# A change to a kernel

A Trainium2 kernel in Tile for eight cores. Each change is traced through the code before it is run; then its result is given, and at the end why.

## The inputs

From the reference program:

~~~python
kernel_name = 'mk_audio_tower_d1_tok_aud1d512_r4_cd9c0c'
~~~

The reference program's inputs, by name, type and shape, before any split over the cores:

~~~text
x: bfloat16 [4, 20000]
L0_tok_W: bfloat16 [48, 128]
L0_tok_b: bfloat16 [128]
L0_tok_effective_scale: bfloat16 [1]
L0_attn_q_real: bfloat16 [128]
L0_attn_q_imag: bfloat16 [128]
L0_attn_k_real: bfloat16 [128]
L0_attn_k_imag: bfloat16 [128]
L0_attn_v_real: bfloat16 [128]
L0_attn_v_imag: bfloat16 [128]
L0_ffn_W_router: bfloat16 [128, 8]
L0_ffn_W1: bfloat16 [8, 128, 512]
L0_ffn_b1: bfloat16 [8, 512]
L0_ffn_W2: bfloat16 [8, 512, 128]
L0_ffn_b2: bfloat16 [8, 128]
~~~

## The kernel

This version passes the check below.

~~~python
import re
import numpy as np
import ml_dtypes
import concourse.bass as bass
from concourse import mybir
F32 = mybir.dt.float32
BF16 = mybir.dt.bfloat16
ALU = mybir.AluOpType
ACT = mybir.ActivationFunctionType
AX = mybir.AxisListType
P = 104
HALF = 416
NK = 832
D = 128
E = 8
EPS = 1e-5
ORDER = """
Q V0 qc0a V1 qc1 S01 vc0 S00 mx01 S11 S10 vc1 mx00 vc2 W1 hc3 S21 W1 mx11 S20 W1 mc0 mx10 NT0 W1 nc0a mx21 W1
T00 mc1 W1 mx20 ex00 T01 ex01 NT1 mc2 S31 nc1a NT2 PV0 mx31 nc2a T10 rec0 T11 ex10 ac0 S30 T20 ex11 bs0 x2_0
mx30 T21 ex20 PV1 ag0 ex21 mc3 ln0 NT3 rec1 PV2 nc3a sd0 ac1 rs0 XP0 bs1 T30 x2_1 xc0v T31 ag1 rec2 ex30 F00
ac2 lg0 ln1 F01 ra0 ex31 x2_2 bs2 rb0 sd1 rl00a ag2 rc0 PV3 rd0 rl01a XP1 re0 F02 xc1v G00 rs1 rf0 ln2 rec3
lg1 rg0 F03 rl02a cb0 ra1 G01 st00 sd2 rl03a ctp0 rb1 F10 ac3 G02 rc1 rs2 rl10a F04 st01 x2_3 XP2 bs3 rd1
rl04a G03 xc2v re1 F11 st02 ctc0 lg2 F05 ag3 rl11a rf1 ra2 G10 rg1 cb1 rl05a st03 bp0 F12 rb2 st10 G04 ln3
rl12a rc2 F06 ba0 G11 sd3 st04 rl06a F13 G05 st11 rd2 rl13a F07 re2 G12 st05 rs3 rl07a F20 rf2 XP3 st12 cb2
G06 rl20a xc3v F14 rg2 G13 st06 rl14a F21 G07 st13 rl21a F15 lg3 st07 G20 rl15a ra3 F22 G14 rb3 st20 rl22a F16
rc3 G21 st14 rd3 F23 rl16a re3 G15 st21 rl23a F17 rf3 ctp1 st15 cb3 G22 rl17a rg3 F30 st22 ctc1 G16 rl30a F24
bp1 st16 G23 rl24a ba1 F31 G17 st23 rl31a F25 G30 st17 rl25a F32 G24 st30 rl32a F26 G31 st24 rl26a F33 G25
st31 rl33a F27 ctp2 st25 G32 rl27a F34 ctc2 G26 st32 rl34a F35 bp2 st26 G33 rl35a ba2 F36 G27 st33 rl36a F37
G34 st27 rl37a ctp3 G35 st34 ctc3 G36 st35 bp3 G37 st36 ba3 st37
"""
def input_shard_spec():
    return {"x": (("core_a", "core_b"), None)}
def _consts():
    n = np.arange(128)
    th = 2 * np.pi * (np.outer(n, n) % 128) / 128
    c = np.cos(th) / np.sqrt(128)
    s = np.sin(th) / np.sqrt(128)
    return np.concatenate([c, s], axis=1).astype(ml_dtypes.bfloat16)
I32 = mybir.dt.int32
def bc(ap, n):
    return bass.AP(ap.tensor, ap.offset, [*ap.ap, [0, n]])
def bc_mid(ap, n):
    a = list(ap.ap)
    return bass.AP(ap.tensor, ap.offset, [a[0], [0, n], *a[1:]])
def kernel(tc, ins, outs):
    nc = tc.nc
    v, sc, te, gp = nc.vector, nc.scalar, nc.tensor, nc.gpsimd
    with (
        tc.sbuf_pool(name="w", bufs=1) as w,
        tc.sbuf_pool(name="work", bufs=2) as wk,
        tc.psum_pool(name="ph", bufs=2) as ph,
        tc.psum_pool(name="py", bufs=2) as py,
        tc.psum_pool(name="pa", bufs=4) as pa,
        tc.manual_schedule(),
    ):
        body(tc, nc, v, sc, te, gp, ins, outs[0], w, wk, ph, py, pa)
def body(tc, nc, v, sc, te, gp, ins, out, w, wk, ph, py, pa):
    x = ins["x"]
    fil_src = {nm: ins["L0_attn_" + nm][:].unsqueeze(1) for nm in
               ["q_real", "k_real", "v_real", "q_imag", "k_imag", "v_imag"]}
    ident = w.tile([128, 128], BF16, name="ident")
    gp.memset(ident[:], 0.0)
    gp.affine_select(out=ident[:], in_=ident[:], compare_op=ALU.not_equal, fill=1.0, base=0,
                     pattern=[[-1, 128]], channel_multiplier=1)
    xr = w.tile([P, 2, 120], BF16, name="xr")
    x_ap = x[:, :]
    nc.sync.dma_start(out=xr[:], in_=bass.AP(x_ap.tensor, x_ap.offset, [[96, P], [9984, 2], [1, 120]]))
    wa = w.tile([49, D], BF16, name="wa")
    sc.dma_start(out=wa[0:48, :], in_=ins["L0_tok_W"][:, :])
    nc.sync.dma_start(out=wa[48:49, :], in_=ins["L0_tok_b"][:].unsqueeze(0))
    cst = w.tile([128, 256], BF16, name="cst")
    cdr = nc.inline_tensor(_consts(), name="consts_k")
    sc.dma_start(out=cst[:], in_=cdr[:, :])
    cm, sm = cst[:, 0:128], cst[:, 128:256]
    es = w.tile([P, 1], BF16, name="es")
    gp.dma_start(out=es[:], in_=bass.AP(ins["L0_tok_effective_scale"][:].tensor, 0, [[0, P], [1, 1]]))
    filb = w.tile([128, 6], BF16, name="filb")
    for i, nm in enumerate(["q_real", "k_real", "v_real", "q_imag", "k_imag", "v_imag"]):
        eng = (nc.sync, nc.sync, gp, sc, nc.sync, gp)[i]
        eng.dma_start(out=filb[:, i : i + 1], in_=fil_src[nm])
    wr = w.tile([128, E], BF16, name="wr")
    gp.dma_start(out=wr[:], in_=ins["L0_ffn_W_router"][:, :])
    wrl = w.tile([128, E], BF16, name="wrl")
    wr_ap = ins["L0_ffn_W_router"][:, :]
    gp.dma_start(out=wrl[:], in_=bass.AP(wr_ap.tensor, 127 * E, [[0, 128], [1, E]]))
    b2 = w.tile([E, D], BF16, name="b2")
    gp.dma_start(out=b2[:], in_=ins["L0_ffn_b2"][:, :])
    w1 = w.tile([128, E, 512], BF16, name="w1")
    w1l = w.tile([127, E, 512], BF16, name="w1l")
    w2 = w.tile([128, E, 4, D], BF16, name="w2")
    w1_ap = ins["L0_ffn_W1"][:, :, :]
    nc.sync.dma_start(out=w1[127:128, :, :], in_=ins["L0_ffn_b1"][:, :].unsqueeze(0))
    for g in range(4):
        es_ = slice(2 * g, 2 * g + 2)
        nc.sync.dma_start(out=w1[0:127, es_, :], in_=w1_ap[es_, 0:127].rearrange("e c h -> c e h"))
        nc.sync.dma_start(
            out=w1l[:, es_, :],
            in_=bass.AP(w1_ap.tensor, 2 * g * 65536 + 127 * 512, [[0, 127], [65536, 2], [1, 512]]),
        )
    for g in range(4):
        es_ = slice(2 * g, 2 * g + 2)
        nc.sync.dma_start(
            out=w2[:, es_], in_=ins["L0_ffn_W2"][:, :, :][es_].rearrange("e (k p) c -> p e k c", p=128)
        )
    fz = w.tile([128, 512], BF16, name="fz")
    v.memset(fz[:], 0.0)
    pidv = v.partition_id() % 2
    segT = w.tile([49, NK], BF16, name="segT")
    v.memset(segT[:], 1.0)
    segS = w.tile([128, 896], BF16, name="segS")
    v.memset(segS[:], 0.0)
    bmat = w.tile([128, 128], BF16, name="bmat")
    v.memset(bmat[:], 0.0)
    wv = w.tile([128, D], BF16, name="wv")
    v.memset(wv[:], 0.0)
    vv = w.tile([128, 7, 132], BF16, name="vv")
    v.memset(vv[:, 0:6, 128:129], 1.0)
    v.memset(vv[:, 6, :], 0.0)
    v.memset(vv[0:64, 6, 128:129], 1.0)
    x2 = w.tile([P, 4, D], BF16, name="x2")
    gp.memset(segS[64:65, :], 1.0)
    zt = w.tile([P, 4, 128], BF16, name="zt")
    gp.memset(zt[:], 0.0)
    tie = w.tile([P, E], F32, name="tie")
    for e in range(E):
        gp.memset(tie[:, e : e + 1], e * 1e-6)
    epst = w.tile([P, 1], F32, name="epst")
    gp.memset(epst[:], EPS)
    wt = pa.tile([128, 512], F32, name="warm", tag="t")
    def warm(n, cols=512):
        for _ in range(n):
            te.matmul(wt[:, 0:cols], fz[:, 0:128], fz[:, 0:cols], start=True, stop=True)
    def filler(n):
        f = pa.tile([128, 512], F32, name="fillt", tag="t")
        for _ in range(n):
            te.matmul(f[:], fz[:, 0:128], fz[:], start=True, stop=True)
    warm(6)
    tt = w.tile([P, 6], F32, name="tt")
    sc.activation(tt[:, 0:1], es[:], ACT.Tanh)
    wsum = w.tile([49, 2], F32, name="wsum")
    wmu = w.tile([49, 2], BF16, name="wmu")
    wc = w.tile([49, D], BF16, name="wc")
    v.tensor_reduce(wsum[:, 0:1], wa[:], AX.X, ALU.add)
    v.tensor_scalar(wsum[:, 1:2], wsum[:, 0:1], 1.0 / D, None, ALU.mult)
    v.tensor_scalar(wc[:], wa[:], wsum[:, 1:2], None, ALU.subtract)
    for h in range(2):
        ps = ph.tile([48, HALF], BF16, name="pseg", tag="t")
        for j in range(4):
            te.transpose(ps[:, j * P : (j + 1) * P], xr[:, h, 24 * j : 24 * j + 48], ident[0:P, 0:P])
        if h == 0:
            v.tensor_copy(segT[0:48, 0:HALF], ps[:])
        else:
            sc.copy(segT[0:48, HALF:NK], ps[:])
    ps = py.tile([128, 49], BF16, name="pwt", tag="t")
    te.transpose(ps[:], wc[:], ident[0:49, 0:49])
    warm(1, 320)
    wct = w.tile([128, 49], BF16, name="wct")
    v.tensor_copy(wct[:], ps[:])
    v.tensor_copy(wmu[:, 0:1], wsum[:, 1:2])
    v.tensor_tensor(wmu[:, 1:2], wsum[:, 1:2], wmu[:, 0:1], ALU.subtract)
    v.tensor_tensor(tt[:, 1:2], tt[:, 0:1], tt[:, 0:1], ALU.mult)
    v.tensor_scalar(tt[:, 3:4], tt[:, 0:1], 0.0, 2.0, ALU.is_ge, ALU.mult)
    v.tensor_scalar(tt[:, 1:2], tt[:, 1:2], 1e-30, None, ALU.max)
    v.tensor_scalar(tt[:, 3:4], tt[:, 3:4], 1.0, None, ALU.subtract)
    v.reciprocal(tt[:, 2:3], tt[:, 1:2])
    zp = [ph.tile([P, 4, D], F32, name=f"zp{h}", tag="t") for h in range(2)]
    mp = pa.tile([P, 8, 2], F32, name="mp", tag="t")
    st = w.tile([P, 14, 8], F32, name="st")
    SS, U2, MEAN, VAR, EU, Y, A, S_, H, UN, TH, MM, R, RU = (st[:, i, :] for i in range(14))
    gm = w.tile([P, 3, 8], F32, name="gm")
    gown = w.tile([P, 3, 4], F32, name="gown")
    junk = w.tile([P, 4, D], BF16, name="junk")
    bn = w.tile([P, 4, 6], F32, name="bn")
    bq = w.tile([P, 4, 2], F32, name="bq")
    for h in range(2):
        for j in range(4):
            i = 4 * h + j
            te.matmul(zp[h][:, j, :], segT[:, i * P : (i + 1) * P], wa[:], start=True, stop=True)
        for k in range(4):
            if h == 0:
                sc.activation(junk[:, k, :], zp[0][:, k, :], ACT.Square, accum_out=SS[:, k : k + 1])
            else:
                v.bn_stats(bn[:, k, :], zp[1][:, k, :])
    pcs = py.tile([128, 2, 49], F32, name="pcsw", tag="t")
    te.matmul(pcs[:, 0, :], cm, wct[:], start=True, stop=True)
    te.matmul(pcs[:, 1, :], sm, wct[:], start=True, stop=True)
    for i in range(8):
        te.matmul(mp[:, i, :], segT[:, i * P : (i + 1) * P], wmu[:], start=True, stop=True)
    pidt = te.partition_id() % 2
    t1 = w.tile([128, 2, 49], F32, name="t1")
    t2 = w.tile([128, 2, 49], F32, name="t2")
    sc.copy(t1[:], pcs[:])
    sc.copy(t2[:, 0, :], pcs[:, 1, :])
    sc.mul(t2[:, 1, :], pcs[:, 0, :], -1.0)
    y = w.tile([128, 2, 3, 49], BF16, name="yfil")
    yt = w.tile([128, 2, 3, 98], F32, name="yt")
    for fs in (slice(0, 2), slice(2, 3)):
        n = fs.stop - fs.start
        for i, t in enumerate((t1, t2)):
            gp.tensor_tensor(yt[:, i, fs], bc_mid(t[:].rearrange("p a b -> p (a b)"), n),
                             bc(filb[:, 3 * i + fs.start : 3 * i + fs.stop], 98), ALU.mult)
        gp.tensor_tensor(
            y[:, :, fs].rearrange("p a f n -> p f a n"), yt[:, 0, fs].rearrange("p f (a n) -> p f a n", a=2),
            yt[:, 1, fs].rearrange("p f (a n) -> p f a n", a=2), ALU.add)
    wrp = w.tile([128, E], BF16, name="wrp")
    gp.tensor_tensor(wrp[:], wr[:], wrl[:], ALU.subtract)
    for e in range(E):
        gp.tensor_tensor(w1[0:127, e, :], w1[0:127, e, :], w1l[:, e, :], ALU.subtract)
    warm(7)
    bm = bn[:, :, 1:6:3]
    v.scalar_tensor_tensor(bq[:], bm, 64.0, bm, ALU.mult, ALU.mult)
    v.tensor_tensor(bq[:], bq[:], bn[:, :, 2:6:3], ALU.add)
    v.tensor_reduce(SS[:, 4:8], bq[:], AX.X, ALU.add)
    v.tensor_scalar(U2, SS, tt[:, 1:2], 1e-30, ALU.mult, ALU.max)
    v.tensor_reduce(MEAN, mp[:], AX.X, ALU.add)
    v.tensor_scalar(Y.bitcast(I32), U2.bitcast(I32), -0.5, 1597463007.0, ALU.mult, ALU.add)
    v.tensor_scalar(tt[:, 2:3], tt[:, 2:3], EPS, None, ALU.mult)
    v.tensor_tensor(A, Y, U2, ALU.mult)
    v.tensor_tensor(tt[:, 4:5], tt[:, 0:1], tt[:, 3:4], ALU.mult)
    v.tensor_tensor(S_, A, Y, ALU.mult)
    v.tensor_tensor(VAR, MEAN, MEAN, ALU.mult)
    v.tensor_scalar(H, S_, 0.375, -1.25, ALU.mult, ALU.add)
    v.scalar_tensor_tensor(VAR, SS, 1.0 / D, VAR, ALU.mult, ALU.subtract)
    v.tensor_tensor(H, H, S_, ALU.mult)
    v.tensor_scalar(EU, U2, tt[:, 2:3], None, ALU.mult)
    v.scalar_tensor_tensor(UN, H, 1.875, A, ALU.add, ALU.mult)
    sc.activation(TH, UN, ACT.Tanh)
    sc.preload_act_table_set("natural_log_exp_and_others")
    v.scalar_tensor_tensor(RU, H, 1.875, Y, ALU.add, ALU.mult)
    ps = py.tile([128, 2, 49], F32, name="ppq", tag="t")
    te.matmul(ps[:], cm, y[:, 0, 0:2, :], start=True, stop=False)
    te.matmul(ps[:], sm, y[:, 1, 0:2, :], start=False, stop=True)
    pqk = w.tile([128, 2, 49], BF16, name="pqk")
    v.tensor_copy(pqk[:], ps[:])
    warm(1)
    pbm = py.tile([49, 49], F32, name="pb", tag="t")
    te.matmul(pbm[:], pqk[:, 0, :], pqk[:, 1, :], start=True, stop=True)
    pwv = py.tile([49, D], F32, name="pwv", tag="t")
    te.matmul(pwv[:], y[:, 0, 2, :], cm, start=True, stop=False)
    te.matmul(pwv[:], y[:, 1, 2, :], sm, start=False, stop=True)
    sc.copy(wv[0:49, :], pwv[:])
    Y2, A2, S2, H2, VM, YM = (w.tile([P, 8], F32, name=f"ch{i}")[:] for i in range(6))
    v.scalar_tensor_tensor(VM, TH, 0.996, VAR, ALU.min, ALU.mult)
    v.tensor_scalar(MM, TH, 0.996, tt[:, 3:4], ALU.min, ALU.mult)
    v.scalar_tensor_tensor(VM, TH, 0.996, VM, ALU.min, ALU.mult)
    G = gm[:, 0, :]
    v.scalar_tensor_tensor(G, RU, tt[:, 4:5], MM, ALU.mult, ALU.mult)
    v.tensor_tensor(VM, VM, EU, ALU.add)
    v.tensor_tensor(gm[:, 1, :], G, MEAN, ALU.mult)
    v.tensor_scalar(Y2.bitcast(I32), VM.bitcast(I32), -0.5, 1597463007.0, ALU.mult, ALU.add)
    v.tensor_scalar(gm[:, 2, :], gm[:, 1, :], -1.0, None, ALU.mult)
    v.tensor_tensor(A2, Y2, VM, ALU.mult)
    v.tensor_tensor(YM, Y2, MM, ALU.mult)
    v.tensor_tensor(S2, A2, Y2, ALU.mult)
    v.tensor_copy(gown[:], gm[:].rearrange("p a (h j) -> p a h j", h=2)[:, :, bass.ds(pidv, 1), :]
                  .rearrange("p a o j -> p a (o j)"))
    v.tensor_scalar(H2, S2, 0.375, -1.25, ALU.mult, ALU.add)
    v.tensor_scalar(bmat[0:49, 0:49], pbm[:], float(1.0 / np.sqrt(128.0)), None, ALU.mult)
    v.tensor_tensor(H2, H2, S2, ALU.mult)
    v.scalar_tensor_tensor(R, H2, 1.875, YM, ALU.add, ALU.mult)
    zown = ph.tile([P, 4, D], F32, name="zown", tag="t")
    for j in range(4):
        te.matmul(zown[:, j, :], segT[:, bass.ds(pidt * HALF + j * P, P)], wa[:], start=True, stop=True)
    warm(5)
    hres = w.tile([P, 4, D], F32, name="hres")
    def t_hc(j):
        sc.activation(hres[:, j, :], zown[:, j, :], ACT.Identity, bias=gown[:, 2, j : j + 1],
                      scale=gown[:, 0, j : j + 1])
    ws = w.tile([P, 2, 4, 49], BF16, name="ws")
    xb = xr[:]
    r4 = R.rearrange("p (h j) -> p h j", h=2)
    t_hc(0)
    t_hc(1)
    sc.copy(ws[:, :, :, 48], r4)
    t_hc(2)
    for h in range(2):
        xwin = bass.AP(xb.tensor, xb.offset + 120 * h, [xb.ap[0], [24, 4], [1, 48]])
        v.tensor_tensor(ws[:, h, :, 0:48], xwin, bc(r4[:, h, :], 48), ALU.mult)
    for h in range(2):
        ps = pa.tile([49, HALF], BF16, name="pseg2", tag="t")
        for j in range(4):
            te.transpose(ps[:, j * P : (j + 1) * P], ws[:, h, j, :], ident[0:P, 0:P])
        if h == 0:
            sc.copy(segS[0:49, 0:HALF], ps[:])
            sc.copy(segS[0:49, NK:896], ps[:, 0:64])
        else:
            v.tensor_copy(segS[0:49, HALF:NK], ps[:])
    qt = w.tile([128, HALF], BF16, name="qt")
    x2T = w.tile([128, 4, P], BF16, name="x2T")
    acc = w.tile([P, 4, D], F32, name="acc")
    CC = w.tile([P, 4, E], F32, name="cc")
    ct = w.tile([E, 4, P], BF16, name="ct")
    rt = w.tile([P, 4, 4, E], F32, name="rt")
    sm_ = w.tile([P, 4, 16], F32, name="small")
    pt, sb = {}, {}
    def t_Q():
        pt["Q"] = ph.tile([128, HALF], F32, name="qp", tag="t")
        te.matmul(pt["Q"][:], bmat[:], segS[:, bass.ds(pidt * HALF, HALF)], start=True, stop=True)
    def t_qc(k, eng="ACT"):
        cols = slice(0, P) if k == 0 else slice(P, HALF)
        copy(eng, qt[:, cols], pt["Q"][:, cols])
    def t_V(g):
        vp = pt["V", g] = py.tile([128, 4, D], F32, name="vp", tag="t")
        for i in range(4 if g == 0 else 3):
            c = 4 * g + i
            te.matmul(vp[:, i, :], segS[:, c * 128 : (c + 1) * 128], wv[:], start=True, stop=True)
    def t_vc(k):
        if k == 0:
            sc.copy(vv[:, 0:4, 0:D], pt["V", 0][:])
        elif k == 1:
            sc.copy(vv[:, 4:6, 0:D], pt["V", 1][:, 0:2, :])
        else:
            sc.copy(vv[0:64, 6, 0:D], pt["V", 1][0:64, 2, :])
    nmx = w.tile([P, 4, 2], F32, name="nmx")
    def t_S(j, h):
        s = pt["S", j, h] = pa.tile([P, HALF], F32, name="s", tag="t")
        te.matmul(s[:], qt[:, j * P : (j + 1) * P], segS[:, h * HALF : (h + 1) * HALF], start=True, stop=True)
    def t_mx(j, h):
        v.tensor_reduce(nmx[:, j, h : h + 1], pt["S", j, h][:], AX.X, ALU.max, negate=True)
    def t_mc(j):
        v.tensor_tensor(zt[:, j, 64:65], nmx[:, j, 0:1], nmx[:, j, 1:2], ALU.min)
    def t_NT(j):
        nt = pt["NT", j] = pa.tile([128, P], F32, name="nt", tag="t")
        te.matmul(nt[:], zt[:, j, :], ident[0:P, 0:P], start=True, stop=True)
    def copy(eng, o, i):
        if eng == "ACT":
            sc.copy(o, i)
        else:
            v.tensor_copy(o, i)
    def t_nc(j, eng="ACT"):
        copy(eng, qt[64:65, j * P : (j + 1) * P], pt["NT", j][64:65, :])
    def t_T(j, b):
        sT = pt["T", j, b] = pa.tile([128, 4, 128], F32, name="sT", tag="t")
        for i in range(4 - b):
            c = 4 * b + i
            te.matmul(sT[:, i, 0:P], segS[:, c * 128 : (c + 1) * 128], qt[:, j * P : (j + 1) * P],
                      start=True, stop=True)
    def t_ex(j, b):
        if b == 0 or ("pT", j) not in sb:
            sb["pT", j] = wk.tile([128, 7, P], BF16, name="pT")
        sc.activation(sb["pT", j][:, 4 * b : 7 if b else 4, :], pt["T", j, b][:, 0 : 4 - b, 0:P], ACT.Exp)
    def t_PV(j):
        op = pt["PV", j] = pa.tile([P, 129], F32, name="op", tag="t")
        for c in range(7):
            te.matmul(op[:], sb["pT", j][:, c, :], vv[:, c, 0:129], start=c == 0, stop=c == 6)
    def col(j, k, n=1):
        return sm_[:, j, k : k + n]
    def t_rec(j):
        v.reciprocal(col(j, 0), pt["PV", j][:, 128:129])
    def t_ac(j):
        v.scalar_tensor_tensor(acc[:, j, :], pt["PV", j][:, 0:D], col(j, 0), hres[:, j, :], ALU.mult, ALU.add)
    def t_bs(j):
        v.bn_stats(col(j, 1, 6), acc[:, j, :])
    def t_ag(j):
        v.bn_aggr(col(j, 7, 2), col(j, 1, 6))
    def t_ln(j):
        sc.activation(col(j, 9), col(j, 8), ACT.Ln, bias=epst[:, 0:1])
    def t_rs(j):
        sc.activation(col(j, 10), col(j, 9), ACT.Exp, scale=-0.5)
    def t_x2(j):
        gp.tensor_copy(x2[:, j, 0:127], acc[:, j, 0:127])
    def t_sd(j):
        sc.activation(x2[:, j, 127:128], col(j, 9), ACT.Exp, scale=0.5)
    def t_XP(j):
        pt["XP", j] = pa.tile([128, P], BF16, name="xp", tag="t")
        te.transpose(pt["XP", j][:], x2[:, j, :], ident[0:P, 0:P])
    def t_xc(j, eng="DVE"):
        copy(eng, x2T[:, j, :], pt["XP", j][:])
    def t_lg(j):
        pt["lg", j] = pa.tile([P, E], F32, name="lg", tag="t")
        te.matmul(pt["lg", j][:], x2T[:, j, :], wrp[:], start=True, stop=True)
    def t_ra(j):
        v.scalar_tensor_tensor(rt[:, j, 0], pt["lg", j][:], col(j, 10), tie[:], ALU.mult, ALU.subtract)
    def t_rb(j):
        v.max(rt[:, j, 1], rt[:, j, 0])
    def t_rc(j):
        v.tensor_scalar(rt[:, j, 2], rt[:, j, 0], rt[:, j, 1, 0:1], None, ALU.subtract)
    def t_rd(j):
        sc.activation(rt[:, j, 2], rt[:, j, 2], ACT.Exp)
    def t_re(j):
        v.scalar_tensor_tensor(rt[:, j, 3], rt[:, j, 0], rt[:, j, 1, 1:2], rt[:, j, 2], ALU.is_ge, ALU.mult,
                               accum_out=col(j, 11))
    def t_rf(j):
        v.reciprocal(col(j, 12), col(j, 11))
    def t_rg(j):
        v.tensor_scalar(CC[:, j], rt[:, j, 3], col(j, 12), col(j, 10), ALU.mult, ALU.mult)
    def t_cb(j):
        sb["cb", j] = wk.tile([P, E], BF16, name="cb")
        gp.tensor_scalar(sb["cb", j][:], rt[:, j, 3], col(j, 12), None, ALU.mult)
    def t_ctp(j):
        pt["ct", j] = pa.tile([E, P], BF16, name="ctp", tag="t")
        te.transpose(pt["ct", j][:], sb["cb", j][:], ident[0:P, 0:P])
    def t_ctc(j):
        sc.copy(ct[:, j, :], pt["ct", j][:])
    def t_bp(j):
        pt["bp", j] = pa.tile([P, D], F32, name="bp", tag="t")
        te.matmul(pt["bp", j][:], ct[:, j, :], b2[:], start=True, stop=True)
    def t_ba(j):
        v.scalar_tensor_tensor(acc[:, j, :], pt["bp", j][:], gown[:, 1, j : j + 1], acc[:, j, :], ALU.add, ALU.add)
    fin = w.tile([P, 4, D], BF16, name="fin")
    def t_F(j, e):
        f = pt["F", j, e] = ph.tile([128, HALF], F32, name="hps", tag="t")
        for k in range(4):
            te.matmul(f[:, k * P : (k + 1) * P], w1[:, e, k * 128 : (k + 1) * 128], x2T[:, j, :],
                      start=True, stop=True)
    def t_rl(j, e, eng="ACT"):
        h = sb["h", j, e] = wk.tile([128, HALF], BF16, name="ht", bufs=4)
        if eng == "ACT":
            sc.activation(h[:], pt["F", j, e][:], ACT.Relu)
        else:
            v.tensor_scalar(h[:], pt["F", j, e][:], 0.0, None, ALU.max)
    def t_G(j, e):
        yp = pt["G", j, e] = py.tile([P, D], F32, name="yp", tag="t")
        for k in range(4):
            te.matmul(yp[:], sb["h", j, e][:, k * P : (k + 1) * P], w2[:, e, k, :], start=k == 0, stop=k == 3)
    def t_st(j, e):
        v.scalar_tensor_tensor(fin[:, j, :] if e == E - 1 else acc[:, j, :], pt["G", j, e][:],
                               CC[:, j, e : e + 1], acc[:, j, :], ALU.mult, ALU.add)
    tasks = dict(
        hc=t_hc, Q=t_Q, qc=t_qc, V=t_V, vc=t_vc, S=t_S, mx=t_mx, mc=t_mc, NT=t_NT, nc=t_nc, T=t_T, ex=t_ex, PV=t_PV,
        rec=t_rec, ac=t_ac, bs=t_bs, ag=t_ag, ln=t_ln, rs=t_rs, sd=t_sd, x2_=t_x2, XP=t_XP, xc=t_xc, lg=t_lg, ra=t_ra,
        rb=t_rb, rc=t_rc, rd=t_rd, re=t_re, rf=t_rf, rg=t_rg, cb=t_cb, ctp=t_ctp, ctc=t_ctc, bp=t_bp, ba=t_ba,
        F=t_F, rl=t_rl, G=t_G, st=t_st,
    )
    every = w.tile([P, 8, 4, D], BF16, name="every")
    o = out[:, :, :].rearrange("b (h p j) d -> p (b h) j d", h=2, j=4)
    with tc.collective(replica_groups=[list(range(8))], shared_outs=[every[:]], sems=4) as cc:
        recv = cc.sems
        for word in ORDER.split():
            name, args, eng = re.fullmatch(r"([A-Za-z]+(?:2_)?)(\d*)([av]?)", word).groups()
            kw = {"eng": {"a": "ACT", "v": "DVE"}[eng]} if eng else {}
            if name == "W":
                filler(int(args))
                continue
            tasks[name](*(int(c) for c in args), **kw)
            if name == "st" and args[1] == "7":
                j = int(args[0])
                inc = cc.remote_dma_broadcast_einops(
                    every[:, :, j, :], fin[:, j, :], remote_sem=recv[j], repeat="R p f -> S p R f"
                )
                cc.wait_inc(recv[j], inc, acquire=[every[:, :, j, :]])
                if j == 1:
                    nc.sync.dma_start(out=o[:, :, 0:2, :], in_=every[:, :, 0:2, :])
                elif j > 1:
                    nc.sync.dma_start(out=o[:, :, j, :], in_=every[:, :, j, :])
~~~

## The check

Each version is built for the chip and then run in the instruction-level simulator with its race detector on. The run must end, and the outputs must be finite and agree with the reference within bounds. A version can fail by a data race, a semaphore race, a deadlock, NaN or inf, wrong values, a read of memory that it has not written, or a refusal by the build. The simulator fills memory that was never written with NaN and refuses most reads of bytes that still belong to an earlier tile. Tile gives a tile its slot at its first write; tiles of one tag take their slots in the order in which the code first writes them, while other ready work may be reordered; a deadlock over slots is found when the kernel is built. The race detector takes semaphore waits and drains, with what follows from them, as order. Queue order serves between TensorE's matmuls and transposes, except in the row-tile case below; on another engine it does not order a compute instruction's write after an earlier compute instruction's read, whatever the distance. It also counts as data races, when nothing orders them, two engines on one PSUM bank and 32-partition quadrant, reads included; two matmuls from different row tiles of one tiling mode into one bank and quadrant; and two Pool instructions in which different Q7 cores both read or both write the same 16 partitions, the cores being counted from each operand's start partition. A wait on an engine's compute instruction covers its earlier compute instructions. Most reads of SBUF or PSUM bytes last written under another tensor's name are refused, padding included.

## Change 1, to the kernel above

~~~diff
--- before.py
+++ after.py
@@ -15,18 +15,18 @@
 E = 8
 EPS = 1e-5
 ORDER = """
-Q V0 qc0a V1 qc1 S01 vc0 S00 mx01 S11 S10 vc1 mx00 vc2 W1 hc3 S21 W1 mx11 S20 W1 mc0 mx10 NT0 W1 nc0a mx21 W1
-T00 mc1 W1 mx20 ex00 T01 ex01 NT1 mc2 S31 nc1a NT2 PV0 mx31 nc2a T10 rec0 T11 ex10 ac0 S30 T20 ex11 bs0 x2_0
-mx30 T21 ex20 PV1 ag0 ex21 mc3 ln0 NT3 rec1 PV2 nc3a sd0 ac1 rs0 XP0 bs1 T30 x2_1 xc0v T31 ag1 rec2 ex30 F00
-ac2 lg0 ln1 F01 ra0 ex31 x2_2 bs2 rb0 sd1 rl00a ag2 rc0 PV3 rd0 rl01a XP1 re0 F02 xc1v G00 rs1 rf0 ln2 rec3
-lg1 rg0 F03 rl02a cb0 ra1 G01 st00 sd2 rl03a ctp0 rb1 F10 ac3 G02 rc1 rs2 rl10a F04 st01 x2_3 XP2 bs3 rd1
-rl04a G03 xc2v re1 F11 st02 ctc0 lg2 F05 ag3 rl11a rf1 ra2 G10 rg1 cb1 rl05a st03 bp0 F12 rb2 st10 G04 ln3
-rl12a rc2 F06 ba0 G11 sd3 st04 rl06a F13 G05 st11 rd2 rl13a F07 re2 G12 st05 rs3 rl07a F20 rf2 XP3 st12 cb2
-G06 rl20a xc3v F14 rg2 G13 st06 rl14a F21 G07 st13 rl21a F15 lg3 st07 G20 rl15a ra3 F22 G14 rb3 st20 rl22a F16
-rc3 G21 st14 rd3 F23 rl16a re3 G15 st21 rl23a F17 rf3 ctp1 st15 cb3 G22 rl17a rg3 F30 st22 ctc1 G16 rl30a F24
-bp1 st16 G23 rl24a ba1 F31 G17 st23 rl31a F25 G30 st17 rl25a F32 G24 st30 rl32a F26 G31 st24 rl26a F33 G25
-st31 rl33a F27 ctp2 st25 G32 rl27a F34 ctc2 G26 st32 rl34a F35 bp2 st26 G33 rl35a ba2 F36 G27 st33 rl36a F37
-G34 st27 rl37a ctp3 G35 st34 ctc3 G36 st35 bp3 G37 st36 ba3 st37
+Q V0 qc0a qc1 V1 S00 vc0 S01 mx00 S10 vc1 W1 mx01 vc2 W1 hc3 S11 mx10 W1 S20 mc0 W1 mx11 NT0 W1 nc0a mx20 W1
+T00 mc1 ex00 T01 NT1 ex01 S21 nc1a PV0 mx21 T11 rec0 T10 mc2 ac0 ex11 NT2 ex10 bs0 x2_0 S30 ag0 nc2a PV1 mx30
+ln0 sd0 rs0 T20 XP0 rec1 ac1 T21 ex20 xc0v bs1 ex21 x2_1 lg0 F00 ag1 ra0 F01 ln1 rb0 S31 rl00a rc0 F02 rd0
+mx31 PV2 rl01a re0 G00 sd1 mc3 rf0 F03 rl02a rec2 rg0 F04 cb0 rs1 ac2 XP1 rl03a G02 st00 NT3 rl04a x2_2 xc1v
+F05 G01 bs2 nc3a lg1 F10 rl05a ag2 st01 F06 ra1 T30 rl10a st02 F07 rb1 rl06a T31 G03 rc1 ln2 G04 rd1 st03 ex30
+F11 ctp0 re1 st04 F12 ex31 G05 rl07a rf1 G06 rg1 cb1 rl11a st05 PV3 ctc0 st06 F13 rl12a G10 rec3 sd2 ac3 bp0
+F14 rs2 rl13a st10 G07 x2_3 ba0 XP2 rl14a G11 bs3 xc2v F15 st07 F16 lg2 st11 rl15a F20 G12 ra2 ag3 rl16a G13
+rb2 st12 ctp1 ln3 F21 rc2 rl20a st13 F17 G14 rd2 rl21a G15 re2 st14 F22 ctc1 rf2 rl17a F23 st15 G20 cb2 sd3
+rl22a rg2 G16 st20 XP3 bp1 rl23a F24 st16 G21 rs3 ba1 rl24a G17 xc3v st21 F25 lg3 st17 F30 rl25a G22 ra3 G23
+rb3 rl30a st22 F26 rc3 F31 st23 G24 rl26a G25 rd3 st24 rl31a F27 ctp2 re3 F32 st25 rl27a rf3 G30 ctc2 rg3 G26
+cb3 rl32a F33 st30 bp2 st26 F34 rl33a G27 ba2 G31 rl34a st27 F35 st31 F36 G32 rl35a G33 rl36a st32 F37 ctp3
+G34 st33 ctc3 rl37a G35 st34 bp3 G36 st35 ba3 G37 st36 st37
 """
 def input_shard_spec():
     return {"x": (("core_a", "core_b"), None)}
@@ -48,9 +48,9 @@
     with (
         tc.sbuf_pool(name="w", bufs=1) as w,
         tc.sbuf_pool(name="work", bufs=2) as wk,
-        tc.psum_pool(name="ph", bufs=2) as ph,
+        tc.psum_pool(name="ph", bufs=3) as ph,
         tc.psum_pool(name="py", bufs=2) as py,
-        tc.psum_pool(name="pa", bufs=4) as pa,
+        tc.psum_pool(name="pa", bufs=3) as pa,
         tc.manual_schedule(),
     ):
         body(tc, nc, v, sc, te, gp, ins, outs[0], w, wk, ph, py, pa)
~~~

### Trace

1. Hunks. Hunk 1 replaces `ORDER`, the sequence in which the task functions are called. It touches the `pa`, `ph` and `py` banks (tag `t` in each), the `wk` tiles `pT` (2 slots), `cb` (2) and `ht` (4), and the order of writes to `acc`, `nmx`, `qt`, `x2`. Hunk 2 sets `ph` from 2 to 3 slots and `pa` from 4 to 3; `py` stays 2. No task body changes.

2. PSUM space. 3 + 2 + 3 = 8 slots of one bank each. The Trainium skill's PSUM page gives 8 banks of 2 KiB per partition, so the pools fill it exactly, as 2 + 2 + 4 did. The largest tiles, `[P, 4, D]` and `[128, 4, 128]` F32, are 2048 bytes, one bank.

3. `pa` before `ORDER`, now with 3 slots. `wt` lives from `warm(6)` to `warm(5)`. `mp` lives until `v.tensor_reduce(MEAN, mp[:], ...)`. That is two live. The two `pseg2` tiles come after `warm(5)`. Three slots are enough.

4. `pa` in `ORDER`, first words. S00, S01: two live; `mx00` frees one; S10 and W1 make three; `mx01` frees S01. S11 makes {S10,S11}, `mx10` frees S10, S20 and W1 make three. `mx11`, then NT0 and W1: {S20,NT0,W}. `nc0a` and `mx20` empty the pool. T00, `ex00`; T01 and NT1: two; S21 after `ex01`: {NT1,S21}. PV0 after `nc1a`: {S21,PV0}. After `mx21`: T11, then T10: {PV0,T11,T10}, three. `ac0` frees PV0 and `ex11` frees T11 before NT2. No excess.

5. `pa`, middle. {NT2,S30}, then PV1 with S30, T20 with PV1, XP0 makes {PV1,T20,XP0}. `ac1` frees PV1 before T21. `ex20`, `xc0v`, `ex21` empty it. S31, PV2, XP1, NT3, lg1, T30, T31 never pass three. The rest holds XP, ctp, bp and lg tiles singly or in pairs. No slot cycle in `pa`.

6. `ph` with 3 slots. F05 and F10, then F06 after `rl05a`; F07 after `rl10a`; F11 and F12 with F07 make three, and `rl07a` precedes F13. Later at most two F tiles are unread. This closes.

7. `py` with 2 slots. G00, G02, then `st00` before G01: {G02,G01}. `st01` and `st02` precede G03 and G04. G05, G06, then `st05`, `st06`. G07, G11, then `st07`, `st11`. At the end G32, G33, `st32`, G34, `st33`, G35. Two suffice everywhere. G02 before G01 is harmless, since each G is a complete group with `start=k == 0`, and st01, st02 still add in turn to `acc`.

8. `ht` with 4 slots. rl00, rl01, G00 leaves {01}; rl02, rl03, G02 leaves {01,03}; rl04, G01 leaves {03,04}; rl05, rl10 give {03,04,05,10}, full. Then comes `rl06a`, with `T31 G03` behind it in the text. Is that a cycle? G03 on TensorE needs `sb["h",0,3]` (written by rl03), w2 and a `py` slot freed by st01/st02. T31 needs `qt` and a third of `pa`. F07, in front of them, needs a `ph` slot, free with only F06 unread. None needs rl06. So ScalarE waits for G03 and TensorE reaches G03: no true cycle. Only a builder that places instructions strictly in text order across engines would get stuck; the printed lines do not show that `manual_schedule` does so. This stays a risk.

9. `ht` afterwards. G03, G04, G05 leave {10,06}; rl07, G06, rl11, rl12 make four; G10 before rl13; G07 before rl14; G11 before rl15; G12 before rl16; the pattern goes on within four.

10. `cb` with 2 slots: ctp0 before cb1, ctp1 before cb2, ctp2 before cb3. Fine.

11. `pT`. The lines are `if b == 0 or ("pT", j) not in sb:` followed by `sb["pT", j] = wk.tile([128, 7, P], BF16, name="pT")`. What order do the ex words take? j=0: `ex00` then `ex01`; the first makes the tile, the second reuses it. j=2: `ex20`, `ex21`. j=3: `ex30`, `ex31`. j=1: `T11 rec0 T10 mc2 ac0 ex11 NT2 ex10`, so b=1 comes first.

12. By hand for j=1. `t_ex(1,1)`: the key `("pT",1)` is absent, so a tile X is made and `X[:, 4:7, :]` is written. `t_ex(1,0)`: `b == 0` is true whatever the key says, so a second tile Y replaces X in `sb`, and the write is `Y[:, 0:4, :]`. Nothing else writes Y. `t_PV(1)` runs `for c in range(7)` with `sb["pT", j][:, c, :]`, which is Y. Chunks 0 to 3 are written; chunks 4, 5 and 6 of Y are not written by anyone under that name.

13. What do those bytes hold? Two `pT` slots exist. The j=0 tile is finished by PV0, before ex11; X has no reader and is finished after its own write. Y therefore gets a slot without waiting, and its 4:7 part was last written by X or by the j=0 tile. Either way the owner was another tile, and the read is refused. Even if it were let through, columns 512 to 831 of the softmax would come from j=0 or from X by luck.

14. Could the slots of `pT` deadlock instead? Y needs one slot; the j=0 tile was released after PV0 and TensorE has passed PV0 already. No.

15. Other dependences in the new order. `qc1` precedes S10. `nc0a`, `nc1a`, `nc2a`, `nc3a` each precede their T words, and S31 precedes `nc3a`. mc2 follows mx21 and mx20; mc3 follows mx31 and mx30. `sd0` and `x2_0` precede XP0. `rg0` precedes st00, and `ba3` precedes st37. These close.

16. Weighing. PV1 reading chunks 4 to 6 of a fresh `pT` tile is certain on every schedule. The five `ht` tiles at `rl06a` could stop only a strictly text-ordered builder, which would come earlier, but no dependence cycle was found. The forecast is a refused read of bytes that the current `pT` tile never wrote.

Verdict before the run: it reads memory that it has not written, or goes out of bounds (chance of passing: 3 in 100).

### Result

The version read memory that it had not written, or went out of bounds.

~~~text
concourse.bass_interp.WorkerFailure: Worker process crashed during simulation: 1 (exit code 1), 2 (exit code 1), 3 (exit code 1), 4 (exit code 1), 5 (exit code 1), 6 (exit code 1), 7 (exit code 1), 8 (exit code 1)
Worker 1 raised RuntimeError: Attempt to read data for sbuf tensor pT_480 (id: 65) accessed memory that's potentially conflicting with
- pT_443 (line 340, id: 63)
(The other workers' errors are in this exception's `raised`, and on stderr.)
~~~

## Trying a fix

Steps 12 and 13 found this fault. In the message, `pT_480` (id 65) is Y, the tile that `ex10` makes after `ex11`, and `pT_443` (id 63) is likely the j=0 tile in that slot. A repair can let both halves share one tile, whichever comes first.

~~~diff
--- before.py
+++ after.py
@@ -337,5 +337,5 @@
                       start=True, stop=True)
     def t_ex(j, b):
-        if b == 0 or ("pT", j) not in sb:
+        if ("pT", j) not in sb:
             sb["pT", j] = wk.tile([128, 7, P], BF16, name="pT")
         sc.activation(sb["pT", j][:, 4 * b : 7 if b else 4, :], pt["T", j, b][:, 0 : 4 - b, 0:P], ACT.Exp)
~~~

`ex11` now makes the only j=1 tile and `ex10` fills its chunks 0 to 3, so PV1 reads seven written chunks. Four `pT` tiles rotate over two slots, with PV0 before `ex20` and PV1 before `ex30`. The new order stays. The five `ht` tiles at `rl06a` did not stop the build before this message. What remains is a fault later than PV1 that the crash hid; a recount of the words and slots shows none. Chance of passing: 91 in 100.

The patched version passed the check.

The run confirms that sharing one `pT` tile ends the refused read, and shows no later fault in the simulator; the patched version was not run on a chip. The patch cures the fault and adds no order. It keeps the new `ORDER` and both pool counts and gives nothing up. That `pT_443` is the j=0 tile was a guess, marked "likely".

## Why change 1 failed

The rule, from the check, is that most reads of bytes last written under another tensor's name are refused. Before the change the same condition stood, but `ORDER` always placed the `ex` word with b=0 first.

By the code a chip would be harmed too: `PV1` would mix stale exponentials, likely those of j=0, into the attention of j=1, and the values made by `ex11` would be lost (not run).

The trace in hindsight. The forecast was right. Steps 11 and 12 decided it, finding the order `ex11` then `ex10` and the second tile.

Step 5 is false in "The rest holds XP, ctp, bp and lg tiles": `PV3` is there too, opened while `ctp0` is unread, which makes two, still under three.

Step 13 holds in "gets a slot without waiting": the slot of j=0 is free once `PV0` has read it, and `ex10` waits for `T10` in any case, which follows `PV0` on TensorE. It left open "X or by the j=0 tile"; the ids make j=0 likely.

Step 8 left a doubt about a strictly text-ordered builder. The failing version reached simulation, and the patched version passes with the same `ORDER` and `bufs=4` for `ht`, so that doubt closes.

To carry over. When a reordering of task calls lets the second half of a tile be written first, check the condition that allocates the tile for every call order, and confirm that both halves land in the tile that is later read.
